# A change to a kernel

A Trainium2 kernel in raw Bass. Each change is traced through the code before it is run; then its result is given, and at the end why.

## The inputs

From the reference program:

~~~python
kernel_name = 'mk_decoder_postln_d1_seqx_r8_c7bbd2'
~~~

The reference program's inputs, by name, type and shape:

~~~text
x: float32 [8, 256, 256]
ctx_2048: float32 [8, 64, 256]
itok_BxS_0_1023: int32 [8, 256]
L0_attn_W_Q: float32 [16, 256, 128]
L0_attn_b_Q: float32 [16, 128]
L0_attn_W_K: float32 [16, 256, 128]
L0_attn_b_K: float32 [16, 128]
L0_attn_W_V: float32 [16, 256, 128]
L0_attn_b_V: float32 [16, 128]
L0_attn_W_O: float32 [16, 128, 256]
L0_attn_b_O: float32 [256]
L0_xattn_W_kvc: float32 [256, 64]
L0_xattn_W_dq: float32 [256, 96]
L0_xattn_W_uq: float32 [96, 2048]
L0_xattn_W_qr: float32 [96, 1024]
L0_xattn_W_uk: float32 [64, 2048]
L0_xattn_W_kr: float32 [64, 64]
L0_xattn_W_uv: float32 [64, 2048]
L0_xattn_W_o: float32 [2048, 256]
L0_ffn_router_w: float32 [8, 256]
L0_ffn_w_gate: float32 [8, 256, 176]
L0_ffn_w_up: float32 [8, 256, 176]
L0_ffn_w_down: float32 [8, 176, 256]
L0_ffn_sw_gate: float32 [256, 704]
L0_ffn_sw_up: float32 [256, 704]
L0_ffn_sw_down: float32 [704, 256]
L0_ffn_shared_gate_w: float32 [256]
~~~

## The kernel

This version passes the check below. Parts that the changes do not touch are left out, as marked.

~~~python
from contextlib import ExitStack
import numpy as np
import concourse.bass as bass
from concourse import mybir
ALU = mybir.AluOpType
ACT = mybir.ActivationFunctionType
F32 = mybir.dt.float32
F32R = mybir.dt.float32r
BF16 = mybir.dt.bfloat16
I32 = mybir.dt.int32
AX_X = mybir.AxisListType.X
P = 128
B, T, D = 8, 256, 256
KC = D // P
TT = T // P
NT = B * TT
H, HD = 16, 128
PAIRS = H // 2
UNITS = 2 * B
KT, KVC, QC, R = 64, 64, 96, 64
LOOKBACK = 8
E, I, SI = 8, 176, 704
GATES = E + 1
CH = -(-(E * I + SI) // P)
LAST = E * I + SI - (CH - 1) * P
GT = 512
GROUPS = B * T // GT
GTT = GT // P
RING = 6
BIG = 1e30
XSCALE = float(1.0 / np.sqrt(HD + R).astype(np.float32))
EPS = 1e-5
NEG = -1e30
def build(nc, t, out, stop=3):
    ctx = ExitStack()
    with ctx:
        def sb(name, shape, dt=F32, where=ctx):
            return where.enter_context(nc.sbuf_tensor(name, shape, dt))
        def sem(name):
            return ctx.enter_context(nc.semaphore(name))
        bank = [ctx.enter_context(nc.psum_tensor(f"bank{i}", [P, 512], F32)) for i in range(8)]
        y = sb("y", [P, NT, D])
        xh = sb("xh", [P, KC, B * T], F32R)
        xl = sb("xl", [P, KC, B * T], F32R)
        ident = sb("ident", [P, P])
        ln_stats = sb("ln_stats", [P, NT, 6])
        ln_mv = sb("ln_mv", [P, NT, 2])
        ln_std = sb("ln_std", [P, NT])
        ln_rstd = sb("ln_rstd", [P, NT])
        eps_t = sb("eps_t", [P, 1])
        identb = sb("identb", [P, P], BF16)
        p0 = ExitStack()
        wukT = sb("wukT", [P, H, KVC], where=p0)
        wuqT = sb("wuqT", [P, H, QC], where=p0)
        wuvT = sb("wuvT", [P, H, KVC], where=p0)
        wox = sb("wox", [P, H, D], where=p0)
        ctxT = sb("ctxT", [P, KC, B * KT], where=p0)
# ... lines 58 to 71 left out
        KP = sb("KP", [QC, B, H, KT], where=p2)
        krT = sb("krT", [P, B, KT], where=p2)
        pen = sb("pen", [P, NT, KT], where=p2)
        RB = sb("RB", [P, 2 * KT], where=p2)
# ... lines 76 to 91 left out
        AT = sb("AT", [KVC, H, QC], where=p2pre)
# ... lines 93 to 99 left out
        VO = sb("VO", [P, PAIRS, D], where=p2loop)
# ... lines 101 to 111 left out
        qkraw = [sb(f"qkraw{i}", [P, KC, 2 * HD], where=p1) for i in range(2)]
# ... lines 113 to 124 left out
        V = sb("V", [P, B, TT, 2 * HD], where=p1)
# ... lines 126 to 169 left out
        A_BANKS, KP_BANKS = (0, 1, 3, 4), (2, 0, 1, 3)
        x_in = [sem(f"x_in{i}") for i in range(4)]
        y_in = sem("y_in")
        cst_in = sem("cst_in")
        bias_in = sem("bias_in")
        qkraw_in = [sem(f"qkraw_in{i}") for i in range(2)]
        vraw_in = sem("vraw_in")
        oraw_in = sem("oraw_in")
        out_done = sem("out_done")
        consts = sem("consts")
        xh_ready = sem("xh_ready")
        xl_ready = sem("xl_ready")
        y_init = sem("y_init")
        w_hi = sem("w_hi")
        wqk_ready = sem("wqk_ready")
        wv_ready = sem("wv_ready")
        wo_ready = sem("wo_ready")
        qk_done = sem("qk_done")
        vmm_done = sem("vmm_done")
        s_done = sem("s_done")
# ... lines 190 to 197 left out
        max_done = sem("max_done")
        ropemul_done = sem("ropemul_done")
        rec_done = sem("rec_done")
        zl_done = sem("zl_done")
        yadd_done = sem("yadd_done")
        norm_done = sem("norm_done")
        rope_done = sem("rope_done")
        stat_done = sem("stat_done")
        mv_done = sem("mv_done")
        std_done = sem("std_done")
        rstd_done = sem("rstd_done")
        xn_done = sem("xn_done")
        xt_done = sem("xt_done")
        xth_done = sem("xth_done")
        xtl_done = sem("xtl_done")
        xw_in = sem("xw_in")
        wqr_in = sem("wqr_in")
        table_in = sem("table_in")
        wdqh_done = sem("wdqh_done")
# ... lines 217 to 231 left out
        rwl_done = sem("rwl_done")
        sel_done = sem("sel_done")
        guh_done = sem("guh_done")
        dnh_done = sem("dnh_done")
# ... lines 236 to 276 left out
        QK, ROT, SC, NORM, TR, PV, ZLO, WO, ADD = 8, 7, 6, 5, 4, 3, 2, 1, 0
        def attention(eng, step):
            for s in range(-QK, 0):
                step(0, 0, s, 0, UNITS)
            with eng.Fori(0, PAIRS - 1) as pair:
                base = pair * UNITS
                for s in range(UNITS):
                    step(base, pair, s, 0, 2 * UNITS)
            for s in range(UNITS):
                step((PAIRS - 1) * UNITS, PAIRS - 1, s, 0, UNITS)
        def where(k):
            return k // UNITS, k % UNITS // B, k % B
        LN_GROUP = 512 // D
        def phase_one_over(eng):
            eng.wait_ge(wo_done, PAIRS * B + 8)
            eng.wait_ge(yadd_done, PAIRS * B)
            eng.wait_ge(rope_done, PAIRS * UNITS)
            eng.wait_ge(zh_done, PAIRS * UNITS)
        def ln_act_std(act, n):
            act.wait_ge(mv_done, NT * (n + 1))
            act.activation(ln_std[:, :], ln_mv[:, :, 1], ACT.Sqrt, bias=eps_t[:, 0:1]).then_inc(std_done, 1)
        def ln_act_hi(act, n):
            for g in range(B):
                act.wait_ge(xt_done, B * n + g + 1)
                act.activation(xh[:, :, g * T:(g + 1) * T], ln_bank[g % 2][:, :], ACT.Copy).then_inc(xth_done, 1)
        def ln_dve_normalise(dve, n):
            dve.wait_ge(std_done, n + 1)
            dve.reciprocal(ln_rstd[:, :], ln_std[:, :]).then_inc(rstd_done, 1)
            dve.wait_ge(rstd_done, n + 1)
            for i in range(NT):
                dve.tensor_scalar(y[:, i, :], y[:, i, :], ln_mv[:, i, 0:1], ln_rstd[:, i:i + 1], ALU.subtract,
                                  ALU.mult).then_inc(xn_done, 1)
        def ln_dve_lo(dve, n):
            for g in range(B):
                dve.wait_ge(xth_done, B * n + g + 1)
                cols = slice(g * T, (g + 1) * T)
                dve.tensor_tensor(xl[:, :, cols], ln_bank[g % 2][:, :], xh[:, :, cols].bitcast(F32),
                                  ALU.subtract).then_inc(xtl_done, 1)
        def ln_pe_transpose(pe, n):
            for g in range(B):
                if g >= 2:
                    pe.wait_ge(xtl_done, B * n + g - 1)
                for i in range(TT):
                    pe.wait_ge(xn_done, NT * n + g * TT + i + 1)
                    for c in range(KC):
                        ins = pe.transpose(ln_bank[g % 2][:, c * T + i * P:c * T + (i + 1) * P],
                                           y[:, g * TT + i, c * P:(c + 1) * P], ident[:, :])
                ins.then_inc(xt_done, 1)
        XW = [(wukT[:, :, :], "wukT"), (wuqT[:, :, :], "wuqT"), (wuvT[:, :, :], "wuvT"), (wox[:, :, :], "wox"),
              (ctxT[:, :, :], "ctxT"), (wkvc[:, :, :], "wkvc"), (wkr[:, :, :], "wkr"), (wdq[:, :, :], "wdq"),
              (seg_i[:, :], "seg"), (keys[:, :], "keys"), (xcosK[:, :], "xcosK"), (xsinK[:, :], "xsinK")]
        def cross(eng, prologue, body):
            prologue()
            with eng.Fori(0, B - 1) as b:
                body(b, True)
            body(B - 1, False)
        R_STEPS = 24
        def phase_two_over(eng):
            eng.wait_ge(f_done, NT)
            eng.wait_ge(y2_done, NT + 2)
            eng.wait_ge(pt_cp, 2 * NT + 2)
        UP = 2
        def mlp(eng, step, end):
            for s in range(-UP, 0):
                step(0, 0, s, 0, CH)
            for s in range(CH):
                step(0, 0, s, 0, 2 * CH)
            end(0)
            with eng.Fori(1, GROUPS - 1) as g:
                for s in range(CH):
                    step(g * CH, g, s, 0, 2 * CH)
                end(g)
            for s in range(CH):
                step((GROUPS - 1) * CH, GROUPS - 1, s, 0, CH)
            end(GROUPS - 1)
        def rows(c):
            return P if c % CH < CH - 1 else LAST
        def reuse(eng, sem_, base, k):
            if isinstance(base, int) and base + k < 2 and k < CH:
                return
            eng.wait_ge(sem_, base + (k if k % CH == 0 else k - 1))
        block = ctx.enter_context(nc.Block())
        @block.sync
        def _(sp):
            def load_pair(pair):
                for hh in range(2):
                    if not isinstance(pair, int):
                        sp.wait_ge(wqk_ready, pair * 2 + (hh - 1))
                    sp.dma_start(qkraw[hh][:, :, :], t["wqk"][pair * 2 + hh]).then_inc(qkraw_in[hh], 16)
            for j in range(4):
                cols = slice(j * 2 * T, (j + 1) * 2 * T)
                sp.dma_start(xraw[:, :, cols], t["xT"][:, :, cols]).then_inc(x_in[j], 16)
                if j == 0:
                    sp.dma_start(qkraw[0][:, :, :], t["wqk"][0]).then_inc(qkraw_in[0], 16)
                    sp.dma_start(cosT[:, :, :], t["cos"]).then_inc(cst_in, 16)
                    sp.dma_start(sinT[:, :, :], t["sin"]).then_inc(cst_in, 16)
                    sp.dma_start(vraw[:, :, :], t["wv"][0]).then_inc(vraw_in, 16)
                    sp.dma_start(qkraw[1][:, :, :], t["wqk"][1]).then_inc(qkraw_in[1], 16)
            sp.dma_start(oraw[:, :, :], t["wo"][0]).then_inc(oraw_in, 16)
            sp.dma_start(y[:, :, :], t["x"]).then_inc(y_in, 16)
            for dst, name in XW:
                sp.dma_start(dst, t[name]).then_inc(xw_in, 16)
            with sp.Fori(0, PAIRS - 1) as pair:
                sp.wait_ge(wqk_ready, pair * 2 + 1)
                sp.dma_start(qkraw[0][:, :, :], t["wqk"][pair * 2 + 2]).then_inc(qkraw_in[0], 16)
                sp.wait_ge(wv_ready, pair + 1)
                sp.dma_start(vraw[:, :, :], t["wv"][pair + 1]).then_inc(vraw_in, 16)
                sp.wait_ge(wqk_ready, pair * 2 + 2)
                sp.dma_start(qkraw[1][:, :, :], t["wqk"][pair * 2 + 3]).then_inc(qkraw_in[1], 16)
                sp.wait_ge(wo_ready, pair + 1)
                sp.dma_start(oraw[:, :, :], t["wo"][pair + 1]).then_inc(oraw_in, 16)
            phase_one_over(sp)
            sp.dma_start(wqr[:, :, :, :], t["wqr"]).then_inc(wqr_in, 16)
            sp.dma_start(xcosQ[:, :], t["xcosQ"]).then_inc(table_in, 16)
            sp.dma_start(xsinQ[:, :], t["xsinQ"]).then_inc(table_in, 16)
            sp.wait_ge(qr_ready, 1)
            sp.wait_ge(a_done, 1)
            for c in range(CH):
                if c >= RING:
                    sp.wait_ge(wg_ready, c - RING + 1)
                sp.dma_start(guraw[:, c % RING, :, :, :], t["wgu"][c]).then_inc(raw_in[c % RING], 16)
                sp.dma_start(dnraw[0:rows(c), c % RING, :], t["wdn"][c, 0:rows(c), :]).then_inc(raw_in[c % RING], 16)
                if c == RING - 1:
                    phase_two_over(sp)
                    sp.dma_start(rwraw[:, :, :], t["rw"]).then_inc(misc_in, 16)
                    sp.dma_start(self_[:, :], t["sel"]).then_inc(misc_in, 16)
                    sp.dma_start(enum[:, :], t["enum"]).then_inc(misc_in, 16)
            for g in range(GROUPS):
                sp.wait_ge(xn_done, 2 * NT + (g + 1) * GTT)
                sp.dma_start(out[:, g * GTT:(g + 1) * GTT, :], y[:, g * GTT:(g + 1) * GTT, :]).then_inc(out_done, 16)
            sp.wait_ge(out_done, 16 * GROUPS)
        @block.gpsimd
        def _(pool):
            splits = [0]
            def split(hi, lo, raw, raw_sem, raw_count, number, ready):
                pool.wait_ge(raw_sem, raw_count)
                pool.tensor_copy(hi, raw).then_inc(w_hi, 1)
                pool.wait_ge(w_hi, number + 1)
                pool.tensor_tensor(lo, raw, hi.bitcast(F32), ALU.subtract).then_inc(ready, 1)
            def split_qk(hh, pair, number):
                split(wqkh[hh][:, :, :], wqkl[hh][:, :, :], qkraw[hh][:, :, :], qkraw_in[hh],
                      (pair + 1) * 16, number, wqk_ready)
            def split_v(pair, number):
                split(wvh[:, :, :], wvl[:, :, :], vraw[:, :, :], vraw_in, (pair + 1) * 16, number, wv_ready)
            pool.memset(eps_t[:, :], EPS).then_inc(consts, 1)
            split_qk(0, 0, 0)
            split_v(0, 1)
            def step(base, pair, s, lo, hi):
                k = s + ROT
                if lo <= k < hi:
                    pool.wait_ge(ropemul_done, base + (k + 1))
                    if not (isinstance(base, int) and base + k < 2):
                        pool.wait_ge(s_done, base + (k - 1))
                    pool.tensor_tensor(qkr[:, k % 2, :, :], rcos[:, k % 2, :, :], rsin[:, k % 2, :, :],
                                       ALU.add).then_inc(rope_done, 1)
                if s == -4:
                    split_qk(1, 0, 2)
                if s == 0:
                    pool.wait_ge(wo_done, pair * B + 8)
                    split(woh[:, :, :], wol[:, :, :], oraw[:, :, :], oraw_in, (pair + 1) * 16, pair * 4 + 3,
                          wo_ready)
                if s == 1 and hi > UNITS:
                    pool.wait_ge(qk_done, base + B)
                    split_qk(0, pair + 1, pair * 4 + 4)
                if s == 3 and hi > UNITS:
                    pool.wait_ge(vmm_done, pair * B + B)
                    split_v(pair + 1, pair * 4 + 5)
                if s == 9 and hi > UNITS:
                    pool.wait_ge(qk_done, base + 2 * B)
                    split_qk(1, pair + 1, pair * 4 + 6)
# ... lines 447 to 475 left out
            def rotary(count):
                for i in range(PAIRS):
                    pool.wait_ge(rq_done, count * PAIRS + (i + 1))
                    pool.tensor_tensor(qrT[:, i, :], rq[:, i % 2, 0, :], rq[:, i % 2, 1, :], ALU.add)\
                        .then_inc(qr_ready, 1)
            def prologue():
                rotary(0)
            def body(b, more):
                if more:
                    pool.wait_ge(c_done, 2 * b + 2)
                    rotary(b + 1)
# ... lines 487 to 505 left out
        def _(act):
# ... lines 507 to 517 left out
            act.wait_ge(cst_in, 80)
            act.activation(identb[:, :], ident[:, :], ACT.Copy).then_inc(consts, 1)
            act.activation(maskb[:, :], maskf[:, :], ACT.Copy).then_inc(consts, 1)
            def step(base, pair, s, lo, hi):
                early = isinstance(base, int) and base == 0
                k = s + QK
                if lo <= k < hi:
                    ahead, hh, b = where(k)
                    act.wait_ge(qk_done, base + (k + 1))
                    if not (early and k < 2):
                        act.wait_ge(ropemul_done, base + (k - 1))
                    for j in range(2):
                        col = (pair + ahead) * 4 + (2 * hh + j)
                        ins = act.activation(qkb[:, k % 2, j, :], bQK[k % 2][:, j * T:(j + 1) * T], ACT.Identity,
                                             bias=bqk[:, bass.ds(col, 1)])
                    ins.then_inc(qkb_done, 1)
                    if hh == 0:
                        act.wait_ge(vmm_done, (pair + ahead) * B + (b + 1))
                        act.wait_ge(pv_done, base + (ahead * UNITS + b + 1))
                        act.activation(V[:, b, :, :], bVO[:, :], ACT.Copy).then_inc(vcopy_done, 1)
                k = s + SC
                if lo <= k < hi:
                    act.wait_ge(max_done, base + (k + 1))
                    if not (early and k < 4):
                        act.wait_ge(t_done, base + (k - 3))
                    act.activation(prob[:, k % 4, 0:P], bS[k % 2][:, 0:P], ACT.Exp, bias=negmax[:, k % 2, 0:1],
                                   accum_out=psums[:, k % 4, 0:1])
                    act.activation(prob[:, k % 4, P:3 * P], bS[k % 2][:, P:3 * P], ACT.Exp,
                                   bias=negmax[:, k % 2, 1:2], accum_out=psums[:, k % 4, 1:2]).then_inc(exp_done, 1)
                k = s + TR
                if lo <= k < hi:
                    act.wait_ge(t_done, base + (k + 1))
                    act.wait_ge(pv_done, base + (k + 7))
                    act.activation(probT[:, k % 2, :], bT[:, 0:3 * P], ACT.Copy).then_inc(ptc_done, 1)
                k = s + PV
                if lo <= k < hi:
                    ahead, hh, b = where(k)
                    act.wait_ge(pv_done, base + (k + 9))
                    act.wait_ge(wo_done, (pair + ahead) * B + (b + 1))
                    act.activation(zh[:, hh, b, :], bZ[k % 2][:, 0:T], ACT.Identity,
                                   bias=bv[:, bass.ds((pair + ahead) * 2 + hh, 1)]).then_inc(zh_done, 1)
            attention(act, step)
            phase_one_over(act)
            act.wait_ge(pre_mm, 1)
            act.activation(kvc[:, :], bank[2][:, :], ACT.Copy).then_inc(pre_cp, 1)
            for g in range(4):
                act.wait_ge(pre_mm, g + 2)
                act.activation(AT[:, 4 * g:4 * g + 4, :], bank[A_BANKS[g]][0:KVC, 0:4 * QC], ACT.Copy)\
                    .then_inc(pre_cp, 1)
# ... lines 567 to 571 left out
                act.wait_ge(pre_mm, h + 10)
                act.activation(KP[:, :, h, :], bank[KP_BANKS[h % 4]][0:QC, :].rearrange("p (b k) -> p b k", b=B),
                               ACT.Copy).then_inc(pre_cp, 1)
            ln_act_hi(act, 0)
            def latent(count):
                act.wait_ge(a_done, count + 1)
                act.activation(qc[:, :], bank[4][0:QC, 0:T], ACT.Copy)
                act.activation(qch[:, :], bank[4][0:QC, 0:T], ACT.Copy).then_inc(qch_done, 1)
            def keys_of(b, count):
                for r in (slice(0, 64), slice(64, P)):
                    act.activation(RB[r, r], krT[r, bass.ds(b, 1), :], ACT.Copy)
                    ins = act.activation(BDh[r, r], kvc[r, bass.ds(b * KT, KT)], ACT.Copy)
                ins.then_inc(bdh_done, 1)
            def exp(b, j):
                act.wait_ge(xsub_done, 2 * b + (j + 1))
                act.activation(xs[:, j, :, :], xs[:, j, :, :], ACT.Exp).then_inc(xexp_done, 1)
            def prologue():
                act.wait_ge(pre_cp, 1)
                act.wait_ge(zero_done, 1)
                act.wait_ge(kr_done, 1)
                keys_of(0, 0)
                latent(0)
            def body(b, more):
                for e in range(4):
                    if e == 2:
                        exp(b, 0)
                    act.wait_ge(vo_mm, 4 * b + (e + 1))
                    if not isinstance(b, int) or b:
                        act.wait_ge(f_done, 2 * b)
                    act.activation(VO[:, 2 * e:2 * e + 2, :], bank[4 + e % 2][:, :], ACT.Copy).then_inc(vo_cp, 1)
# ... lines 602 to 615 left out
            act.wait_ge(misc_in, 48)
            act.activation(sel[:, :], self_[:, :], ACT.Copy).then_inc(sel_done, 1)
            for g in range(GROUPS):
                act.wait_ge(lgT_mm, g + 1)
# ... lines 620 to 629 left out
            def step(base, g, s, lo, hi):
                k = s + UP
                if lo <= k < hi:
                    b, r = k % CH % 2, rows(k)
                    act.wait_ge(g_done, base + (k + 1))
                    reuse(act, gut_done, base, k)
                    act.activation(act_g[0:r, b, :], bank[b][0:r, :], ACT.Silu).then_inc(silu_done, 1)
                    act.wait_ge(hf_done, base + (k + 1))
                    reuse(act, d_done, base, k)
                    act.activation(hh_[0:r, b, :], hf[0:r, b, :], ACT.Copy).then_inc(hh_done, 1)
                if s == 4 and not (isinstance(g, int) and g == 0):
                    std(g - 1)
            def std(g):
                act.wait_ge(mv_done, 2 * NT + g * GTT + GTT)
                cols = bass.ds(g * GTT, GTT)
                act.activation(ln_std[:, cols], ln_mv[:, cols, 1], ACT.Sqrt, bias=eps_t[:, 0:1]).then_inc(std_done, 1)
            def end(g):
                if isinstance(g, int) and g == GROUPS - 1:
                    std(g)
            mlp(act, step, end)
        @block.vector
        def _(dve):
            for b in range(B):
                dve.wait_ge(xh_ready, b + 1)
# ... lines 654 to 657 left out
            def step(base, pair, s, lo, hi):
                early = isinstance(base, int) and base == 0
                k = s + NORM
                if lo <= k < hi:
                    dve.wait_ge(exp_done, base + (k + 1))
                    dve.reciprocal(prec[:, k % 4, :], psums[:, k % 4, :]).then_inc(rec_done, 1)
                    dve.wait_ge(rec_done, base + (k + 1))
                    dve.tensor_scalar(prob[:, k % 4, 0:P], prob[:, k % 4, 0:P], prec[:, k % 4, 0:1], None, ALU.mult)
                    dve.tensor_scalar(prob[:, k % 4, P:3 * P], prob[:, k % 4, P:3 * P], prec[:, k % 4, 1:2],
                                      None, ALU.mult).then_inc(norm_done, 1)
                k = s + ROT
                if lo <= k < hi:
                    dve.wait_ge(qkb_done, base + (k + 1))
                    if not (early and k < 2):
                        dve.wait_ge(rope_done, base + (k - 1))
                    dve.tensor_tensor(rcos[:, k % 2, :, :], qkb[:, k % 2, :, :], cosT[:, :, :], ALU.mult)
                    dve.tensor_tensor(rsin[0:64, k % 2, :, :], qkb[64:P, k % 2, :, :], sinT[64:P, :, :], ALU.mult)
                    dve.tensor_tensor(rsin[64:P, k % 2, :, :], qkb[0:64, k % 2, :, :], sinT[0:64, :, :],
                                      ALU.mult).then_inc(ropemul_done, 1)
                k = s + ADD
                if lo <= k < hi and where(k)[1] == 1:
                    b = where(k)[2]
                    dve.wait_ge(wo_done, pair * B + (b + 9))
                    if early and b == 0:
                        dve.wait_ge(y_init, NT)
                    if not early or b:
                        dve.wait_ge(yadd_done, pair * B + b)
                    dve.tensor_tensor(y[:, 2 * b:2 * b + 2, :], bVO[:, :], y[:, 2 * b:2 * b + 2, :],
                                      ALU.add).then_inc(yadd_done, 1)
                k = s + ZLO
                if lo <= k < hi:
                    ahead, hh, b = where(k)
                    dve.wait_ge(zh_done, base + (k + 1))
                    dve.scalar_tensor_tensor(zl[:, hh, b, :], bZ[k % 2][:, 0:T],
                                             bv[:, bass.ds((pair + ahead) * 2 + hh, 1)],
                                             zh[:, hh, b, :].bitcast(F32), ALU.add, ALU.subtract).then_inc(zl_done, 1)
                k = s + SC
                if lo <= k < hi:
                    dve.wait_ge(s_done, base + (k + 1))
                    if not (early and k < 2):
                        dve.wait_ge(exp_done, base + (k - 1))
                    dve.tensor_reduce(negmax[:, k % 2, 0:1], bS[k % 2][:, 0:P], AX_X, ALU.max, negate=True)
                    dve.tensor_reduce(negmax[:, k % 2, 1:2], bS[k % 2][:, P:3 * P], AX_X, ALU.max,
                                      negate=True).then_inc(max_done, 1)
                if s == -1:
                    dve.wait_ge(y_in, 16)
                    for i in range(NT):
                        dve.tensor_tensor(y[:, i, :], y[:, i, :], bo[:, :], ALU.add).then_inc(y_init, 1)
                    dve.wait_ge(y_init, NT)
            attention(dve, step)
            dve.wait_ge(yadd_done, PAIRS * B)
            for i in range(NT):
                dve.bn_stats(ln_stats[:, i, :], y[:, i, :]).then_inc(stat_done, 1)
            for i in range(NT):
                dve.wait_ge(stat_done, i + 1)
                dve.bn_aggr(ln_mv[:, i, :], ln_stats[:, i, :]).then_inc(mv_done, 1)
            ln_dve_normalise(dve, 0)
            phase_one_over(dve)
# ... lines 716 to 725 left out
            def latent(count):
                dve.wait_ge(qch_done, count + 1)
                dve.tensor_tensor(qcl[:, :], bank[4][0:QC, 0:T], qch[:, :].bitcast(F32), ALU.subtract).then_inc(qcl_done, 1)
            def rotary(count):
                for i in range(PAIRS):
                    dve.wait_ge(qr_mm, count * PAIRS + (i + 1))
                    if not (isinstance(count, int) and count * PAIRS + i < 2):
                        dve.wait_ge(qr_ready, count * PAIRS + (i - 1))
                    src = bank[4 + (i + 1) % 2]
                    dve.tensor_tensor(rq[:, i % 2, 0, :], src[:, 0:T], xcosQ[:, :], ALU.mult)
                    dve.tensor_tensor(rq[:, i % 2, 1, :], src[:, T:2 * T], xsinQ[:, :], ALU.mult).then_inc(rq_done, 1)
            def keys_of(b, count):
                dve.wait_ge(bdh_done, count + 1)
                for r in (slice(0, 64), slice(64, P)):
                    ins = dve.tensor_tensor(BDl[r, r], kvc[r, bass.ds(b * KT, KT)], BDh[r, r].bitcast(F32), ALU.subtract)
                ins.then_inc(bd_ready, 1)
            def softmax_in(b, j):
                n = 2 * b + (j + 1)
                dve.wait_ge(c_done, n)
                if not isinstance(b, int) or b:
                    dve.wait_ge(e_done, 4 * b)
                for half in range(2):
                    dve.scalar_tensor_tensor(xs[:, j, 8 * half:8 * half + 8, :],
                                             bank[2 * j + half][:, :].rearrange("p (h k) -> p h k", h=8), XSCALE,
                                             pen[:, bass.ds(2 * b + j, 1), :].broadcast_to([P, 8, KT]),
                                             ALU.mult, ALU.add).then_inc(xs_done, 1)
                dve.wait_ge(xs_done, 4 * b + (2 * j + 2))
# ... lines 753 to 756 left out
            def softmax_out(b, j):
                n = 2 * b + (j + 1)
                dve.wait_ge(xexp_done, n)
                dve.tensor_reduce(xsum[:, j, :], xs[:, j, :, :], AX_X, ALU.add).then_inc(xsum_done, 1)
                dve.wait_ge(xsum_done, n)
                dve.reciprocal(xrec[:, j, :], xsum[:, j, :]).then_inc(xrec_done, 1)
                dve.wait_ge(xrec_done, n)
                dve.tensor_tensor(xs[:, j, :, :], xs[:, j, :, :], xrec[:, j, :].unsqueeze(2).broadcast_to([P, H, KT]),
                                  ALU.mult).then_inc(xp_ready, 1)
            def add_stats(b, j):
                n = 2 * b + (j + 1)
                dve.wait_ge(f_done, n)
                rows = y[:, bass.ds(2 * b + j, 1), :]
                dve.tensor_tensor(rows, bank[2 * j][:, 0:D], rows, ALU.add).then_inc(y2_done, 1)
                dve.wait_ge(y2_done, n + 2)
                dve.bn_stats(ln_stats[:, bass.ds(2 * b + j, 1), :], rows).then_inc(stat_done, 1)
                dve.wait_ge(stat_done, NT + n)
                dve.bn_aggr(ln_mv[:, bass.ds(2 * b + j, 1), :], ln_stats[:, bass.ds(2 * b + j, 1), :]).then_inc(mv_done, 1)
            def prologue():
                dve.wait_ge(table_in, 32)
                dve.wait_ge(zero_done, 1)
                keys_of(0, 0)
                latent(0)
                rotary(0)
                dve.wait_ge(pen_step, 5)
            def body(b, more):
                softmax_in(b, 0)
                softmax_in(b, 1)
                softmax_out(b, 0)
                if more:
                    keys_of(b + 1, b + 1)
                    latent(b + 1)
                    rotary(b + 1)
                softmax_out(b, 1)
                add_stats(b, 0)
                add_stats(b, 1)
# ... lines 793 to 796 left out
            def then(ins):
                count[0] += 1
                ins.then_inc(r_step, 1)
                dve.wait_ge(r_step, count[0])
# ... lines 801 to 832 left out
            def step(base, g, s, lo, hi):
                k = s + UP
                if lo <= k < hi:
                    b, r = k % CH % 2, rows(k)
                    dve.wait_ge(silu_done, base + (k + 1))
                    dve.wait_ge(u_done, base + (k + 1))
                    dve.tensor_tensor(gu_t[0:r, b, :], bank[2 + b][0:r, :], act_g[0:r, b, :], ALU.mult).then_inc(gut_done, 1)
                    dve.wait_ge(gut_done, base + (k + 1))
                    dve.wait_ge(k_done, base + (k + 1))
                    reuse(dve, hh_done, base, k)
                    dve.tensor_tensor(hf[0:r, b, :], bank[4 + b][0:r, :], gu_t[0:r, b, :], ALU.mult).then_inc(hf_done, 1)
                    dve.wait_ge(hh_done, base + (k + 1))
                    dve.tensor_tensor(hl_[0:r, b, :], hf[0:r, b, :], hh_[0:r, b, :].bitcast(F32),
                                      ALU.subtract).then_inc(hl_done, 1)
                if s == 5 and not (isinstance(g, int) and g == 0):
                    normalise(g - 1)
            def normalise(g):
                dve.wait_ge(std_done, g + 3)
                dve.reciprocal(ln_rstd[:, bass.ds(g * GTT, GTT)], ln_std[:, bass.ds(g * GTT, GTT)]).then_inc(rstd_done, 1)
                dve.wait_ge(rstd_done, g + 3)
                for i in range(GTT):
                    rows_ = y[:, bass.ds(g * GTT + i, 1), :]
                    dve.tensor_scalar(rows_, rows_, ln_mv[:, bass.ds(g * GTT + i, 1), 0],
                                      ln_rstd[:, bass.ds(g * GTT + i, 1)], ALU.subtract, ALU.mult).then_inc(xn_done, 1)
            def end(g):
                dve.wait_ge(d_done, g * CH + CH)
                for j in range(2):
                    part = y[:, bass.ds(g * GTT + 2 * j, 2), :]
                    dve.tensor_tensor(part, bank[6 + j][:, :], part, ALU.add).then_inc(y3_done, 1)
                dve.wait_ge(y3_done, g * 2 + 2)
                for i in range(GTT):
                    dve.bn_stats(ln_stats[:, bass.ds(g * GTT + i, 1), :], y[:, bass.ds(g * GTT + i, 1), :]).then_inc(stat_done, 1)
                dve.wait_ge(stat_done, 2 * NT + g * GTT + GTT)
                for i in range(GTT):
                    dve.bn_aggr(ln_mv[:, bass.ds(g * GTT + i, 1), :], ln_stats[:, bass.ds(g * GTT + i, 1), :])\
                        .then_inc(mv_done, 1)
                if isinstance(g, int) and g == GROUPS - 1:
                    normalise(g)
            mlp(dve, step, end)
        @block.tensor
        def _(pe):
            pe.wait_ge(consts, 3)
            pe.sem_inc(pv_done, 8)
            pe.sem_inc(wo_done, 8)
            def three_pass(dst, lh, ll, rh, rl, first, last):
                pe.matmul(dst, lh, rh, start=first, stop=False)
                pe.matmul(dst, ll, rh, start=False, stop=False)
                return pe.matmul(dst, lh, rl, start=False, stop=last)
            def step(base, pair, s, lo, hi):
                early = isinstance(base, int) and base == 0
                k = s + SC
                if lo <= k < hi:
                    pe.wait_ge(rope_done, base + (k + 1))
                    if not (early and k < 2):
                        pe.wait_ge(exp_done, base + (k - 1))
                    dst, r = bS[k % 2], qkr[:, k % 2, :, :]
                    pe.matmul(dst[:, 0:P], r[:, 0, 0:P], r[:, 1, 0:P], start=True, stop=False)
                    pe.matmul(dst[:, 0:P], identb[:, :], maskb[:, :], start=False, stop=True)
                    pe.matmul(dst[:, P:3 * P], r[:, 0, P:T], r[:, 1, :], start=True, stop=False)
                    pe.matmul(dst[:, 2 * P:3 * P], identb[:, :], maskb[:, :], start=False, stop=True).then_inc(s_done, 1)
                k = s + QK
                if lo <= k < hi:
                    ahead, hh, b = where(k)
                    if early and hh == 0 and ahead == 0:
                        pe.wait_ge(xl_ready, b + 1)
                    if b == 0:
                        pe.wait_ge(wqk_ready, pair * 2 + (2 * ahead + hh + 1))
                    if not (early and k < 2):
                        pe.wait_ge(qkb_done, base + (k - 1))
                    cols = slice(b * T, (b + 1) * T)
# ... lines 903 to 992 left out
            def latent(b, count):
                for c in range(KC):
                    ins = three_pass(bank[4][0:QC, 0:T], wdqh[:, c, :], wdql[:, c, :], xh[:, c, bass.ds(b * T, T)],
                                     xl[:, c, bass.ds(b * T, T)], c == 0, c == KC - 1)
                ins.then_inc(a_done, 1)
            def rotary(b, count):
                for i in range(PAIRS):
                    if i == 0:
                        pe.wait_ge(qcl_done, count + 1)
                    if i >= 2:
                        pe.wait_ge(rq_done, count * PAIRS + (i - 1))
                    for j in range(2):
                        ins = three_pass(bank[4 + (i + 1) % 2][:, j * T:(j + 1) * T], wqrh[:, i, j, :], wqrl[:, i, j, :],
                                         qch[:, :], qcl[:, :], True, True)
                    ins.then_inc(qr_mm, 1)
            def prologue():
                latent(0, 0)
                rotary(0, 0)
# ... lines 1011 to 1062 left out
            for i in range(NT):
                pe.wait_ge(lgT_cp, i // GTT + 1)
                ins = pe.transpose(bank[4][:, i * GATES:(i + 1) * GATES], lgT[:, i * P:(i + 1) * P],
                                   ident[0:GATES, 0:GATES])
            ins.then_inc(lg_mm, 1)
            def combined():
                pe.wait_ge(r_step, R_STEPS)
                for i in range(NT):
                    j, n = i // 8, i % 8
                    ins = pe.transpose(bank[5 + j].bitcast(BF16)[0:3 * GATES, n * P:(n + 1) * P],
                                       cpart[:, i, :, :].rearrange("p a e -> p (a e)"), identb[:, :])
                    if n == 7:
                        ins.then_inc(comb_mm, 1)
                pe.wait_ge(comb_cp, 2)
                pe.wait_ge(sel_done, 1)
            def step(base, g, s, lo, hi):
                k = s + UP
                if lo <= k < hi:
                    c, b, r = k % CH, k % CH % 2, rows(k)
                    cols = bass.ds((g + k // CH) * GT, GT)
                    pe.wait_ge(wg_ready, c + 1)
                    for j, used in ((0, silu_done), (1, gut_done)):
                        reuse(pe, used, base, k)
                        for kc in range(KC):
                            ins = three_pass(bank[2 * j + b][0:P, :], guh[:, c, j, kc, 0:P], gul[:, c, j, kc, 0:P],
                                             xh[:, kc, cols], xl[:, kc, cols], kc == 0, kc == KC - 1)
                        ins.then_inc((g_done, u_done)[j], 1)
                    if isinstance(base, int) and base + k == 0:
                        combined()
                    reuse(pe, hf_done, base, k)
                    pe.matmul(bank[4 + b][:, :], sel[:, c * P:(c + 1) * P], combT[:, cols], start=True, stop=True)\
                        .then_inc(k_done, 1)
                k = s
                if lo <= k < hi:
                    b, r = k % 2, rows(k)
                    pe.wait_ge(hl_done, base + (k + 1))
                    if k == 0 and not (isinstance(g, int) and g == 0):
                        pe.wait_ge(y3_done, g * 2)
                    for i in range(GTT):
                        rs = slice(i * P, (i + 1) * P)
                        dst = bank[6 + i // 2][:, i % 2 * D:(i % 2 + 1) * D]
                        for n, (l, w) in enumerate(((hh_, dnh), (hl_, dnh), (hh_, dnl))):
                            ins = pe.matmul(dst, l[0:r, b, rs], w[0:r, k, :], start=k == 0 and n == 0 and i % 2 == 0,
                                            stop=k == CH - 1 and n == 2, skip_group_check=True)
                    ins.then_inc(d_done, 1)
            mlp(pe, step, lambda g: None)
def rope_tables():
    inv = (1.0 / np.float32(10000.0) ** (np.arange(0, HD, 2, dtype=np.float32) / HD)).astype(np.float32)
    ang = np.outer(np.arange(T, dtype=np.float32), inv).T
    scale = np.float32(HD ** -0.5)
    cos, sin = np.cos(ang), np.sin(ang)
    cos = np.concatenate([cos, cos])
    sin = np.concatenate([sin, -sin])
    return [np.ascontiguousarray(np.stack([a * scale, a], axis=1).astype(np.float32)) for a in (cos, sin)]
def layout(inp):
    n = {k: np.asarray(v) for k, v in inp.items()}
    x = n["x"]
    perm = np.concatenate([np.arange(0, HD, 2), np.arange(1, HD, 2)])
    a = {}
    a["xT"] = x.reshape(B * T, KC, P).transpose(2, 1, 0)
    a["x"] = x.reshape(NT, P, D).transpose(1, 0, 2)
    wq = n["L0_attn_W_Q"][:, :, perm].reshape(H, KC, P, HD)
    wk = n["L0_attn_W_K"][:, :, perm].reshape(H, KC, P, HD)
    a["wqk"] = np.concatenate([wq, wk], axis=3).transpose(0, 2, 1, 3)
    wv = n["L0_attn_W_V"].reshape(PAIRS, 2, KC, P, HD)
    a["wv"] = wv.transpose(0, 3, 2, 1, 4).reshape(PAIRS, P, KC, 2 * HD)
    a["wo"] = n["L0_attn_W_O"].reshape(PAIRS, 2, HD, D).transpose(0, 2, 1, 3)
    a["bqk"] = np.stack([n["L0_attn_b_Q"][:, perm], n["L0_attn_b_K"][:, perm]], axis=1).reshape(2 * H, HD).T
    a["bv"] = n["L0_attn_b_V"].T
    a["bo"] = np.broadcast_to(n["L0_attn_b_O"], (P, D))
    a["cos"], a["sin"] = rope_tables()
    gate = np.concatenate([n["L0_ffn_w_gate"].transpose(1, 0, 2).reshape(D, E * I), n["L0_ffn_sw_gate"]], axis=1)
    up = np.concatenate([n["L0_ffn_w_up"].transpose(1, 0, 2).reshape(D, E * I), n["L0_ffn_sw_up"]], axis=1)
    down = np.concatenate([n["L0_ffn_w_down"].reshape(E * I, D), n["L0_ffn_sw_down"]], axis=0)
    pad = CH * P - (E * I + SI)
    gu = np.pad(np.stack([gate, up]), ((0, 0), (0, 0), (0, pad)))
    a["wgu"] = gu.reshape(2, KC, P, CH, P).transpose(3, 2, 0, 1, 4)
    a["wdn"] = np.pad(down, ((0, pad), (0, 0))).reshape(CH, P, D)
    rw = np.concatenate([n["L0_ffn_router_w"].T, n["L0_ffn_shared_gate_w"][:, None]], axis=1)
    a["rw"] = np.pad(rw, ((0, 0), (0, P - GATES))).reshape(KC, P, P).transpose(1, 0, 2)
    expert = np.minimum(np.arange(CH * P) // I, E)
    a["sel"] = np.tile((expert[None, :] == np.arange(GATES)[:, None]).astype(np.float32), (3, 1))
    a["enum"] = np.broadcast_to(np.arange(E, dtype=np.float32), (P, E))
    swap = np.concatenate([np.arange(R // 2, R), np.arange(0, R // 2)])
    twice = lambda w, axis=-1: np.concatenate([w, w], axis=axis)
    a["wukT"] = n["L0_xattn_W_uk"].reshape(KVC, H, HD).transpose(2, 1, 0)
    a["wuqT"] = n["L0_xattn_W_uq"].reshape(QC, H, HD).transpose(2, 1, 0)
    a["wuvT"] = n["L0_xattn_W_uv"].reshape(KVC, H, HD).transpose(2, 1, 0)
    a["wox"] = n["L0_xattn_W_o"].reshape(H, HD, D).transpose(1, 0, 2)
    a["ctxT"] = n["ctx_2048"].reshape(B * KT, KC, P).transpose(2, 1, 0)
    a["wkvc"] = twice(n["L0_xattn_W_kvc"].reshape(KC, P, KVC).transpose(1, 0, 2))
    wkr = n["L0_xattn_W_kr"]
    a["wkr"] = np.stack([twice(wkr), twice(wkr[:, swap])], axis=1)
    a["wdq"] = n["L0_xattn_W_dq"].reshape(KC, P, QC).transpose(1, 0, 2)
    wqr = n["L0_xattn_W_qr"].reshape(QC, PAIRS, 2, R)
    a["wqr"] = np.stack([wqr, wqr[..., swap]], axis=2).reshape(QC, PAIRS, 2, 2 * R)
    a["seg"] = n["itok_BxS_0_1023"].reshape(NT, P).T
    a["keys"] = np.broadcast_to(np.arange(KT, dtype=np.float32), (P, KT))
    for name, count in (("K", KT), ("Q", T)):
        half = R // 2
        inv = (1.0 / np.float32(10000.0) ** (np.arange(half, dtype=np.float32) / half)).astype(np.float32)
        ang = (np.arange(count, dtype=np.float32)[:, None] * inv).T
        a["xcos" + name] = np.tile(np.cos(ang), (4, 1)).astype(np.float32)
        a["xsin" + name] = np.tile(np.concatenate([-np.sin(ang), np.sin(ang)]), (2, 1)).astype(np.float32)
    a["ident"] = np.eye(P, dtype=np.float32)
    q = np.arange(P)
    a["mask"] = np.where(q[None, :] > q[:, None], np.float32(NEG), np.float32(0))
    return {k: np.ascontiguousarray(v) for k, v in a.items()}
def program(arrays):
    import concourse.bacc as bacc
    nc = bacc.Bacc("TRN2", target_bir_lowering=False, num_devices=1)
    t = {k: nc.dram_tensor("in_" + k, v.shape, mybir.dt.from_np(v.dtype), kind="ExternalInput").ap()
         for k, v in arrays.items()}
    out = nc.dram_tensor("out", (B * T, D), F32, kind="ExternalOutput").ap()
    build(nc, t, out.rearrange("(n p) d -> p n d", p=P))
    return nc
def kernel(**inputs):
    from concourse.bass_utils import run_bass_kernel_spmd
    arrays = layout(inputs)
    nc = program(arrays)
    r = run_bass_kernel_spmd(nc, [{"in_" + k: v for k, v in arrays.items()}], core_ids=[0])
    return r.results[0]["out"].reshape(B, T, D)
~~~

## The check

Each version is built for the chip and then run in the instruction-level simulator with its race detector on. The run must end, and the outputs must be finite and agree with the reference within bounds. A version can fail by a data race, a semaphore race, a deadlock, NaN or inf, wrong values, a read of memory that it has not written, or a refusal by the build. The simulator fills memory that was never written with NaN and refuses most reads of bytes that still belong to an earlier tile.

## Change 1, to the kernel above

~~~diff
--- before.py
+++ after.py
@@ -31,7 +31,7 @@
 XSCALE = float(1.0 / np.sqrt(HD + R).astype(np.float32))
 EPS = 1e-5
 NEG = -1e30
-def build(nc, t, out, stop=3):
+def build(nc, t, out):
     ctx = ExitStack()
     with ctx:
         def sb(name, shape, dt=F32, where=ctx):
@@ -45,6 +45,7 @@
         ident = sb("ident", [P, P])
         ln_stats = sb("ln_stats", [P, NT, 6])
         ln_mv = sb("ln_mv", [P, NT, 2])
+        mv_tile = sb("mv_tile", [P, GTT, 2])
         ln_std = sb("ln_std", [P, NT])
         ln_rstd = sb("ln_rstd", [P, NT])
         eps_t = sb("eps_t", [P, 1])
@@ -204,6 +205,7 @@
         rope_done = sem("rope_done")
         stat_done = sem("stat_done")
         mv_done = sem("mv_done")
+        aggr_done = sem("aggr_done")
         std_done = sem("std_done")
         rstd_done = sem("rstd_done")
         xn_done = sem("xn_done")
@@ -358,11 +360,6 @@
         block = ctx.enter_context(nc.Block())
         @block.sync
         def _(sp):
-            def load_pair(pair):
-                for hh in range(2):
-                    if not isinstance(pair, int):
-                        sp.wait_ge(wqk_ready, pair * 2 + (hh - 1))
-                    sp.dma_start(qkraw[hh][:, :, :], t["wqk"][pair * 2 + hh]).then_inc(qkraw_in[hh], 16)
             for j in range(4):
                 cols = slice(j * 2 * T, (j + 1) * 2 * T)
                 sp.dma_start(xraw[:, :, cols], t["xT"][:, :, cols]).then_inc(x_in[j], 16)
@@ -410,6 +407,7 @@
             splits = [0]
             def split(hi, lo, raw, raw_sem, raw_count, number, ready):
                 pool.wait_ge(raw_sem, raw_count)
+                pool.wait_ge(consts, 1)
                 pool.tensor_copy(hi, raw).then_inc(w_hi, 1)
                 pool.wait_ge(w_hi, number + 1)
                 pool.tensor_tensor(lo, raw, hi.bitcast(F32), ALU.subtract).then_inc(ready, 1)
@@ -526,6 +524,7 @@
                     act.wait_ge(qk_done, base + (k + 1))
                     if not (early and k < 2):
                         act.wait_ge(ropemul_done, base + (k - 1))
+                    act.wait_ge(consts, 1)
                     for j in range(2):
                         col = (pair + ahead) * 4 + (2 * hh + j)
                         ins = act.activation(qkb[:, k % 2, j, :], bQK[k % 2][:, j * T:(j + 1) * T], ACT.Identity,
@@ -554,6 +553,7 @@
                     ahead, hh, b = where(k)
                     act.wait_ge(pv_done, base + (k + 9))
                     act.wait_ge(wo_done, (pair + ahead) * B + (b + 1))
+                    act.wait_ge(consts, 1)
                     act.activation(zh[:, hh, b, :], bZ[k % 2][:, 0:T], ACT.Identity,
                                    bias=bv[:, bass.ds((pair + ahead) * 2 + hh, 1)]).then_inc(zh_done, 1)
             attention(act, step)
@@ -578,6 +578,7 @@
                 act.activation(qc[:, :], bank[4][0:QC, 0:T], ACT.Copy)
                 act.activation(qch[:, :], bank[4][0:QC, 0:T], ACT.Copy).then_inc(qch_done, 1)
             def keys_of(b, count):
+                act.wait_ge(consts, 1)
                 for r in (slice(0, 64), slice(64, P)):
                     act.activation(RB[r, r], krT[r, bass.ds(b, 1), :], ACT.Copy)
                     ins = act.activation(BDh[r, r], kvc[r, bass.ds(b * KT, KT)], ACT.Copy)
@@ -641,6 +642,7 @@
                     std(g - 1)
             def std(g):
                 act.wait_ge(mv_done, 2 * NT + g * GTT + GTT)
+                act.wait_ge(consts, 1)
                 cols = bass.ds(g * GTT, GTT)
                 act.activation(ln_std[:, cols], ln_mv[:, cols, 1], ACT.Sqrt, bias=eps_t[:, 0:1]).then_inc(std_done, 1)
             def end(g):
@@ -769,9 +771,11 @@
                 rows = y[:, bass.ds(2 * b + j, 1), :]
                 dve.tensor_tensor(rows, bank[2 * j][:, 0:D], rows, ALU.add).then_inc(y2_done, 1)
                 dve.wait_ge(y2_done, n + 2)
-                dve.bn_stats(ln_stats[:, bass.ds(2 * b + j, 1), :], rows).then_inc(stat_done, 1)
+                dve.bn_stats(ln_stats[:, j, :], rows).then_inc(stat_done, 1)
                 dve.wait_ge(stat_done, NT + n)
-                dve.bn_aggr(ln_mv[:, bass.ds(2 * b + j, 1), :], ln_stats[:, bass.ds(2 * b + j, 1), :]).then_inc(mv_done, 1)
+                dve.bn_aggr(mv_tile[:, j, :], ln_stats[:, j, :]).then_inc(aggr_done, 1)
+                dve.wait_ge(aggr_done, n)
+                dve.tensor_copy(ln_mv[:, bass.ds(2 * b + j, 1), :], mv_tile[:, j:j + 1, :]).then_inc(mv_done, 1)
             def prologue():
                 dve.wait_ge(table_in, 32)
                 dve.wait_ge(zero_done, 1)
@@ -861,11 +865,13 @@
                     dve.tensor_tensor(part, bank[6 + j][:, :], part, ALU.add).then_inc(y3_done, 1)
                 dve.wait_ge(y3_done, g * 2 + 2)
                 for i in range(GTT):
-                    dve.bn_stats(ln_stats[:, bass.ds(g * GTT + i, 1), :], y[:, bass.ds(g * GTT + i, 1), :]).then_inc(stat_done, 1)
+                    dve.bn_stats(ln_stats[:, i, :], y[:, bass.ds(g * GTT + i, 1), :]).then_inc(stat_done, 1)
                 dve.wait_ge(stat_done, 2 * NT + g * GTT + GTT)
                 for i in range(GTT):
-                    dve.bn_aggr(ln_mv[:, bass.ds(g * GTT + i, 1), :], ln_stats[:, bass.ds(g * GTT + i, 1), :])\
-                        .then_inc(mv_done, 1)
+                    ins = dve.bn_aggr(mv_tile[:, i, :], ln_stats[:, i, :])
+                ins.then_inc(aggr_done, 1)
+                dve.wait_ge(aggr_done, NT + g + 1)
+                dve.tensor_copy(ln_mv[:, bass.ds(g * GTT, GTT), :], mv_tile[:, :, :]).then_inc(mv_done, GTT)
                 if isinstance(g, int) and g == GROUPS - 1:
                     normalise(g)
             mlp(dve, step, end)
@@ -1090,6 +1096,7 @@
                     if isinstance(base, int) and base + k == 0:
                         combined()
                     reuse(pe, hf_done, base, k)
+                    pe.wait_ge(sel_done, 1)
                     pe.matmul(bank[4 + b][:, :], sel[:, c * P:(c + 1) * P], combT[:, cols], start=True, stop=True)\
                         .then_inc(k_done, 1)
                 k = s
@@ -1168,17 +1175,16 @@
     q = np.arange(P)
     a["mask"] = np.where(q[None, :] > q[:, None], np.float32(NEG), np.float32(0))
     return {k: np.ascontiguousarray(v) for k, v in a.items()}
-def program(arrays):
-    import concourse.bacc as bacc
-    nc = bacc.Bacc("TRN2", target_bir_lowering=False, num_devices=1)
+def program(nc, arrays):
     t = {k: nc.dram_tensor("in_" + k, v.shape, mybir.dt.from_np(v.dtype), kind="ExternalInput").ap()
          for k, v in arrays.items()}
     out = nc.dram_tensor("out", (B * T, D), F32, kind="ExternalOutput").ap()
     build(nc, t, out.rearrange("(n p) d -> p n d", p=P))
-    return nc
 def kernel(**inputs):
+    import concourse.bacc as bacc
     from concourse.bass_utils import run_bass_kernel_spmd
     arrays = layout(inputs)
-    nc = program(arrays)
+    nc = bacc.Bacc("TRN2", target_bir_lowering=False, num_devices=1)
+    program(nc, arrays)
     r = run_bass_kernel_spmd(nc, [{"in_" + k: v for k, v in arrays.items()}], core_ids=[0])
     return r.results[0]["out"].reshape(B, T, D)
~~~

### Trace

1. Hunks in order.
 - `build` loses the parameter `stop`.
 - New SBUF tensor `mv_tile` [P, GTT, 2].
 - New semaphore `aggr_done`.
 - `load_pair` is removed from the sync block.
 - `split` on gpsimd gains `pool.wait_ge(consts, 1)`.
 - The scalar step gains `act.wait_ge(consts, 1)` before the `qkb` write and before the `zh` write. `keys_of` and the MLP `std` gain the same.
 - `add_stats` uses `ln_stats[:, j, :]` and `mv_tile[:, j, :]`, then copies to `ln_mv`.
 - The MLP `end` uses `ln_stats[:, i, :]` and `mv_tile[:, i, :]`, one `aggr_done` increment, and a copy that adds GTT to `mv_done`.
 - The PE step gains `pe.wait_ge(sel_done, 1)` before the `sel` matmul.
 - `program` now takes `nc`, and `kernel` builds it.

2. Host code and removed names. `kernel` makes `nc`, then calls `program(nc, arrays)`, which still calls `build(nc, t, out...)` with three arguments. No printed line reads the variable `stop`; the printed `stop=` are matmul keywords. `load_pair` has no printed caller: the sync block issues its `qkraw` loads inline, with waits on `wqk_ready` kept in its `Fori`. The removed wait went with a body that never ran.

3. Space. `mv_tile` takes 4 × 2 × 4 = 32 bytes per partition. Growth is small. One semaphore more is set against the 256 on the core, of which some are reserved; the total cannot be formed because declarations are left out.

4. `add_stats` counts. B = 8, NT = 16, n = 2b + j + 1.
 - b=0, j=0: n=1, `stat_done` wait 17, `aggr_done` wait 1, and `mv_done` reaches 17.
 - b=3, j=1: n=8, waits 24 and 8.
 - b=7, j=1: n=16, waits 32 and 16, and `mv_done` reaches 32.
 Each call makes one increment of each, so the values match. The only printed incrementer of `aggr_done` is VectorE.

5. Can slot j be overwritten before its reader is done? For `ln_stats[:, j, :]`, `bn_aggr` reads it and `dve.wait_ge(aggr_done, n)` follows before any later `bn_stats`. For `mv_tile[:, j, :]`, the copy at b is followed by `bn_aggr` into the same slot at b+1. Between them the same engine waits for completion of its own later instructions, such as `dve.wait_ge(y2_done, n + 2)` and `dve.wait_ge(stat_done, NT + n)`. VectorE is a strict FIFO in the Trainium skill, so the earlier copy has read its source by then. The read-after-write from `bn_aggr` to the copy, which that engine does not make safe by itself, has the `aggr_done` wait.

6. MLP `end`.
 - g=0: `stat_done` wait 32 + 0 + 4 = 36; `aggr_done` wait 17; `mv_done` goes from 32 to 36.
 - g=2: waits 44 and 19; `mv_done` becomes 44.
 - g=3: waits 48 and 20; `mv_done` becomes 48.
 `std(g)` waits `2 * NT + g * GTT + GTT` = 36, 44, 48, which matches. Only the fourth `bn_aggr` increments, and the queue is FIFO, so 17 stands for all four. Before `end(g+1)` rewrites `mv_tile`, `normalise(g)` at s == 5 has waited `std_done` g + 3, whose activation waited the copy's `mv_done`. That slot reuse is closed.

7. Operands of the copies. `ln_mv[:, bass.ds(2 * b + j, 1), :]` and `mv_tile[:, j:j + 1, :]` are both [128, 1, 2]; in `end` both sides are [128, 4, 2]. All are fp32 SBUF starting at partition 0. `bn_stats` now has a [128, 6] output with a [128, 1, 256] input: the element counts per partition are those of phase one. The increment by GTT = 4 departs from the skill's short statement that compute semaphores step by 1, while `pe.sem_inc(pv_done, 8)` is a different form. Whether the builder objects is not shown, so no finding is rested on it.

8. `sel_done`. `act.activation(sel[:, :], self_[:, :], ACT.Copy).then_inc(sel_done, 1)` makes the value 1, and `combined()` already waits for it at the first chunk, just before the new line. The new wait is met from then on. No cycle: ScalarE issues that copy before its MLP steps and waits `misc_in` 48 just before it.

9. `consts`. Printed increments are `pool.memset(eps_t[:, :], EPS).then_inc(consts, 1)` on gpsimd, and the `identb` and `maskb` copies on scalar. The only earlier printed wait is `pe.wait_ge(consts, 3)`, which needs all three and so has one meaning. The new waits ask for 1, which is fewer than the total.

10. Can different increments meet a wait for 1? Take the first `split_qk(0, 0, 0)`. Gpsimd issues the memset, waits `qkraw_in[0]` 16, then waits `consts` 1. The scalar copies wait `act.wait_ge(cst_in, 80)`, which counts DMA arrivals. Nothing printed makes `identb` follow gpsimd's wait, or makes gpsimd's wait follow `identb`. So the value 1 may come from the memset or from the `identb` copy. The memset stands earlier on the gpsimd queue, yet issue is not completion, and the skill says the eight Q7 cores are not ordered against each other by consecutive Pool instructions. In the value sense the wait does not say which increment it saw. The scalar lines before `cst_in` are left out and could hold an ordering edge; none is printed.

11. Are the scalar waits the same? At the `qkb` write, ScalarE has passed `qk_done`, which follows `wqk_ready` on PE. That follows the gpsimd split, itself after the memset. Its own two increments lie earlier on its FIFO queue. The ambiguity is much narrower there, and the `zh`, `keys_of` and `std` waits come later still. None can hang: `consts` only rises, and no clear is printed.

12. Does the gpsimd ambiguity harm data? The split reads `qkraw` and writes `wqkh`; it does not read `eps_t`, and its own `qkraw_in` wait covers the load. Values would stay right, so this would be a finding of the semaphore check alone, not wrong numbers or a data race.

13. Weighing. The statistics rewrite counts out exactly and its slots are ordered. No deadlock or unwritten read was found. The one open place is `pool.wait_ge(consts, 1)` at the first split: two engines increment `consts` unordered, and a wait for 1 can be met by either. This ordering gap is present on every schedule and is met at the start of the kernel. The forecast is a semaphore race, with real doubt, because the memset of the waiting engine itself precedes the wait.

Verdict before the run: it fails with a semaphore race (chance of passing: 42 in 100).

### Result

The version failed with a semaphore race.

~~~text
SemaphoreRace: Activation (I-632) increments semaphore 112:consts from 1 to 2 and is not ordered after Pool (I-186)'s wait for it >= 1, which can be met by Pool (I-183) (incremented it to 1) and also by this update: on hardware the wait may pass after either.
~~~

## Trying a fix

Step 10 found this. Pool's wait I-186 for `consts` >= 1 in `split` can be met by I-183, the `eps_t` memset, or by Activation's I-632, likely the `identb` copy. ScalarE's increments need ordering after the memset; one wait there serves every new wait for 1.

~~~diff
--- before.py
+++ after.py
@@ -515,4 +515,5 @@
                     act.wait_ge(bias_in, 32)
             act.wait_ge(cst_in, 80)
+            act.wait_ge(consts, 1)
             act.activation(identb[:, :], ident[:, :], ACT.Copy).then_inc(consts, 1)
             act.activation(maskb[:, :], maskf[:, :], ACT.Copy).then_inc(consts, 1)
~~~

The memset alone can now raise `consts` to 1; both ScalarE increments follow it, so every wait for 1 counts the same update, and PE's wait for 3 is unchanged. The memset waits for nothing printed, so no deadlock is expected. The remaining risk is a hidden fault in the reused `ln_stats` and `mv_tile` slots, or in the `mv_done` step of GTT, though their counts and slot reuse work out. Passing is likely. Chance of passing: 86 in 100.

The patched version passed the check.

The pass confirms that one ScalarE wait, before both of its `consts` increments, removes the race. It also shows no second fault behind it in the statistics rewrite. The patched version was not run on a chip. The patch cures the fault and keeps the whole change; it gives up the freedom of the `identb` and `maskb` copies to run before the memset lands. Another place to mend is `split`, whose wait protects no read of `eps_t`, but dropping it takes back a part of the change.

## Why change 1 failed

The rule behind the message is that an increment which a wait for at least a count did not count is safe when it is ordered after the wait, or after the increments that the wait counted. Here the scalar increments had neither order. The patch supplies the second.

Before the change the only printed wait on `consts` was `pe.wait_ge(consts, 3)`, which needs all three updates and so cannot mistake one for another.

On a chip (not run) the printed code points to no harm. An early pass lets `split` run before the memset lands, but `split` reads `qkraw` or `vraw` under their own DMA waits, not `eps_t`, and PE still waited for 3.

The trace in hindsight. The forecast was right. Step 10 decided it, and step 9 gave the count of three updates that it rests on. Step 12 rightly kept data harm out.

Step 11's "The ambiguity is much narrower there" is weaker than it need be. If PE alone increments `qk_done`, as that step assumes (the increment is in left-out lines), no ambiguity is left at the scalar `qkb` wait: `pe.wait_ge(consts, 3)` stands first on the tensor queue, so `consts` is already 3 there.

Recounted and sound: `aggr_done` 1, 8, 16, then 17, 19, 20; `mv_done` 36, 44, 48. Step 7's doubt over `.then_inc(mv_done, GTT)` is settled for the build and the simulator, since the patched version holds that line and passed. Step 10 noted that scalar lines before `cst_in` were left out; the message shows that they held no sufficient ordering.

To carry over. When a change adds a wait for a partial count on a semaphore, check that every increment the wait does not count is ordered after that wait or after the increments it counts. If not, add that order, or give the awaited event its own semaphore and lower the total elsewhere.
